# A change to a kernel

A Trainium2 kernel in raw Bass. Each change is traced through the code before it is run; then its result is given, and at the end why.

## The inputs

From the reference program:

~~~python
kernel_name = 'mk_adaln_d1_jaxref_r8_ff96c9'
~~~

The reference program's inputs, by name, type and shape:

~~~text
L0_attn_x: float32 [16, 256, 128]
L0_attn_w_q: float32 [128, 128]
L0_attn_w_k: float32 [128, 128]
L0_attn_w_v: float32 [128, 128]
L0_attn_w_o: float32 [128, 128]
L0_ffn_k0: bool [256, 512]
L0_ffn_k1: bool [512, 512]
L0_ffn_k2: bool [512, 128]
L0_ffn_s0: float32 []
L0_ffn_s1: float32 []
L0_ffn_s2: float32 []
L0_c: float32 [16, 128]
L0_wmod: float32 [128, 768]
~~~

## The kernel

This version passes the check below. Parts that the changes do not touch are left out, as marked.

~~~python
import concourse.bass as bass
from concourse import mybir
from contextlib import ExitStack
import numpy as np
BATCHES, SEQ, EMB, HEADS = 16, 256, 128, 16
HEAD_DIM = EMB // HEADS
HIDDEN = 512
LANES = 128
TILES = SEQ // LANES
PARTS = 3
PRODUCTS = [(0, 0), (0, 1), (0, 2), (1, 0), (1, 1), (2, 0)]
STACK = len(PRODUCTS) * HEAD_DIM
SCORE_ROWS = STACK + PARTS
MCOLS = PARTS * HEADS
RING = 4
# ... lines 16 to 21 left out
class Batch:
    def __init__(self, turn, k):
        self.turn, self.k = turn, k
        self.slot, self.pair = k % RING, k % 2
        self.known = k if isinstance(turn, int) else None
    def plus(self, d):
        return Batch(self.turn, self.k + d)
    def exists(self):
        return self.known is None or 0 <= self.known < BATCHES
    def number(self):
        return self.turn * RING + self.k
    def count(self, each, extra):
        return self.turn * (RING * each) + (self.k * each + extra)
    def in_slot(self, each):
        return self.turn * each + (self.k // RING + 1) * each
    def capped(self, ahead):
        n = self.count(1, ahead)
        return min(n, BATCHES) if isinstance(n, int) else n
def wait(engine, sem, value):
    if not isinstance(value, int) or value > 0:
        engine.wait_ge(sem, value)
def adaln_block(nc: bass.Bass, x, wq, wk, wv, wo, rope, eye, c_t, wmod, k0, k1, k2, scales, out):
# ... lines 44 to 48 left out
    with ctx:
        def sb(name, shape, dt=f32):
            return ctx.enter_context(nc.sbuf_tensor(name, shape, dt))
        def ps(name, shape):
            return ctx.enter_context(nc.psum_tensor(name, shape, f32))
        def sem(name):
            return ctx.enter_context(nc.semaphore(name))
        X = sb("X", [LANES, BATCHES, TILES, EMB])
        WQ = sb("WQ", [EMB, 2, EMB])
        WK = sb("WK", [EMB, 2, EMB])
        WV = sb("WV", [EMB, EMB])
        WO = sb("WO", [EMB, EMB])
        ROPE = sb("ROPE", [LANES, 2, 2 * SEQ])
        EYE = sb("EYE", [LANES, LANES])
        EYEB = sb("EYEB", [LANES, LANES], bf16)
        CT = sb("CT", [EMB, BATCHES])
        SILU = sb("SILU", [EMB, 3, BATCHES])
        WMOD = sb("WMOD", [EMB, 6 * EMB])
        MOD = sb("MOD", [EMB, 6, BATCHES])
        GATE = sb("GATE", [EMB, 4, 2, BATCHES])
        SCALE = sb("SCALE", [LANES, 3])
# ... lines 70 to 72 left out
        BN = sb("BN", [LANES, TILES, 6])
        MEANVAR = sb("MEANVAR", [LANES, 2, TILES, 2])
        CONST = sb("CONST", [LANES, 3, GROUP])
        LN = sb("LN", [LANES, 4, TILES])
        XH = sb("XH", [LANES, TILES, EMB])
        HT = sb("HT", [EMB, SEQ])
# ... lines 79 to 85 stand in the diff
        NREST = sb("NREST", [LANES, TILES, 2, HEADS // 2])
        NPART = sb("NPART", [LANES, TILES, LANES], bf16)
        MROW = sb("MROW", [MCOLS, SEQ], bf16)
        PT = sb("PT", [LANES, 2 * QUAD, TILES, SEQ])
        OTS = sb("OTS", [LANES, HEADS // QUAD, SEQ])
        RDEN = sb("RDEN", [LANES, TILES, HEADS])
        YN = sb("YN", [LANES, TILES, EMB])
        YT = sb("YT", [EMB, SEQ])
        OE = sb("OE", [EMB, SEQ])
        U0 = sb("U0", [EMB, 2, HIDDEN], u8)
        U1 = sb("U1", [LANES, BLOCKS, HIDDEN], u8)
        U2 = sb("U2", [LANES, BLOCKS, EMB], u8)
        W0 = sb("W0", [EMB, HIDDEN], f32r)
        W1 = sb("W1", [LANES, BLOCKS, HIDDEN], f32r)
        W2 = sb("W2", [LANES, BLOCKS, EMB], f32r)
# ... lines 101 to 103 left out
        FXH = sb("FXH", [LANES, GROUP, EMB])
        FH = sb("FH", [EMB, 2, SEQ])
        WDIFF = sb("WDIFF", [EMB, HIDDEN])
        FHHI = sb("FHHI", [EMB, 2 * SEQ], f32r)
        FHLO = sb("FHLO", [EMB, 2 * SEQ], f32r)
        HI = [sb(f"HI{n}", [LANES, BLOCKS, GROUP * LANES], f32r) for n in range(2)]
        LO = [sb(f"LO{n}", [LANES, BLOCKS, GROUP * LANES], f32r) for n in range(2)]
        FY = sb("FY", [EMB, 2, SEQ])
        OUT = sb("OUT", [LANES, GROUP, EMB])
        S1 = [ps(f"S1{n}", [LANES, TILES, SEQ]) for n in range(3)]
        S2 = [ps(f"S2{n}", [LANES, TILES, SEQ]) for n in range(2)]
        OT = ps("OT", [LANES, 2, SEQ])
        PA = ps("PA", [LANES, 2 * SEQ])
# ... lines 117 to 127 stand in the diff
        q_ready, k_ready, v_ready, v_copied = sem("q_ready"), sem("k_ready"), sem("v_ready"), sem("v_copied")
        turned_q, turned_k, sum_ready = sem("turned_q"), sem("turned_k"), sem("sum_ready")
        part1, rest_ready, part2, part3 = sem("part1"), sem("rest_ready"), sem("part2"), sem("part3")
        stack_ready = [sem(f"stack_ready{n}") for n in range(RING)]
        mrows_ready = [sem(f"mrows_ready{n}") for n in range(RING)]
        s1_ready, max_ready, mpart_step, mparts_ready = sem("s1_ready"), sem("max_ready"), sem("mpart_step"), sem("mparts_ready")
        mT_ready, mT_copied = sem("mT_ready"), sem("mT_copied")
        s2_ready, exp_ready, pv_ready, ot_copied = sem("s2_ready"), sem("exp_ready"), sem("pv_ready"), sem("ot_copied")
        y_turned, rden_ready, y_normed = sem("y_turned"), sem("rden_ready"), sem("y_normed")
        yT_ready, yT_copied, o_ready, o_gated = sem("yT_ready"), sem("yT_copied"), sem("o_ready"), sem("o_gated")
        o_turned, x1_ready = sem("o_turned"), sem("x1_ready")
        fw_ready = sem("fw_ready")
        f_bn, f_stats, f_ln_step, f_ln = sem("f_bn"), sem("f_stats"), sem("f_ln_step"), sem("f_ln")
        f_xhat, f_xT, f_hT, f_hhi, f_hlo = sem("f_xhat"), sem("f_xT"), sem("f_hT"), sem("f_hhi"), sem("f_hlo")
        sign_step, wdiff_ready = sem("sign_step"), sem("wdiff_ready")
        block_ready, hi_ready, lo_ready = sem("block_ready"), sem("hi_ready"), sem("lo_ready")
# ... lines 144 to 157 stand in the diff
            return FBANKS[f][:, :, :].rearrange("p a t -> p (a t)")
# ... lines 159 to 185 stand in the diff
                wait(sp, mT_copied, b.count(1, 1))
                for half in range(2):
                    row, n = 64 * half + STACK, PARTS * HEADS // 2
                    sp.dma_start(ST[b.slot][row:row + PARTS, :, 0, :],
                                 MROW[half * n:(half + 1) * n, :]).then_inc(mrows_ready[b.slot], 16)
            def whole_stack(b):
                for last, parts in enumerate((part1, part2, part3)):
                    stack(b, parts, last)
            def iteration(b):
                if b.plus(1).exists():
                    max_rows(b.plus(1))
                if b.plus(3).exists():
                    whole_stack(b.plus(3))
# ... lines 199 to 203 left out
            with sp.Fori(0, 3) as turn:
                for j in range(RING):
                    iteration(Batch(turn, 1 + j))
            for b in range(13, BATCHES):
                iteration(Batch(0, b))
            for g in range(GROUPS):
                sp.wait_ge(out_ready, g + 1)
                sp.dma_start(out_v[:, 2 * g:2 * g + 2, :, :], OUT[:, :, :]).then_inc(out_stored, 16)
            sp.wait_ge(out_stored, 16 * GROUPS)
        @block.gpsimd
# ... lines 214 to 222 stand in the diff
                wait(pool, stats_ready, b.count(1, 1))
                wait(pool, xhat_ready, b.count(1, 0))
                mv = MEANVAR[:, b.pair]
                pool.tensor_tensor(LN[:, 0, :], mv[:, :, 1], CONST[:, 1, 0:TILES], ALU.add).then_inc(ln_step, 1)
                wait(pool, ln_step, b.count(3, 1))
                pool.tensor_tensor(LN[:, 1, :], LN[:, 0, :], CONST[:, 0, 0:TILES], ALU.pow).then_inc(ln_step, 1)
                wait(pool, ln_step, b.count(3, 2))
                pool.tensor_tensor(LN[:, 2, :], mv[:, :, 0], LN[:, 1, :], ALU.mult).then_inc(ln_step, 1)
                wait(pool, ln_step, b.count(3, 3))
                pool.tensor_tensor(LN[:, 3, :], LN[:, 2, :], CONST[:, 2, 0:TILES], ALU.mult).then_inc(ln_ready, 1)
            def rotate_and_split(b):
                wait(pool, turned_k, b.count(1, 1))
# ... lines 235 to 263 stand in the diff
                    iteration(Batch(turn, 1 + j))
            pool.wait_ge(ffn_loaded, 48)
            pool.wait_ge(sign_step, 5)
            pool.tensor_scalar(W1[:, :, :], U1[:, :, :], SIGN2[:, 0, 1:2], SIGN2[:, 1, 1:2],
                               ALU.mult, ALU.add).then_inc(fw_ready, 1)
            pool.tensor_scalar(W2[:, :, :], U2[:, :, :], 2.0, -1.0, ALU.mult, ALU.add).then_inc(fw_ready, 1)
            def f_norm(g):
# ... lines 271 to 273 left out
                pool.tensor_tensor(FLN[:, 0, :], FMV[:, :, 1], CONST[:, 1, :], ALU.add).then_inc(f_ln_step, 1)
# ... lines 275 to 280 left out
            def h_low(g):
                pool.wait_ge(f_hhi, g + 1)
                pool.tensor_tensor(FHLO[:, :], FH[:, :, :].rearrange("p a t -> p (a t)"),
                                   FHHI[:, :].bitcast(f32), ALU.subtract).then_inc(f_hlo, 1)
            for g in range(2):
                f_norm(g)
                h_low(g)
            with pool.Fori(2, GROUPS) as g:
                f_norm(g)
# ... lines 290 to 296 stand in the diff
                wait(act, xT_ready, b.count(1, 0))
                for t in range(TILES):
                    ins = act.activation(XH[:, t, :], X[:, at(b), t, :], ACT.Identity,
                                         bias=LN[:, 3, t:t + 1], scale=LN[:, 1, t:t + 1])
                ins.then_inc(xhat_ready, 1)
            def at(b):
                return b.known if b.known is not None else bass.ds(b.number(), 1)
            def col(tile, j, b):
                n = b.number() if b.known is None else b.known
                return tile[:, j, bass.ds(n, 1)] if b.known is None else tile[:, j, n:n + 1]
# ... lines 307 to 322 stand in the diff
                if h % QUAD == 0:
                    wait(act, pv_ready, b.count(4, h // QUAD - 1))
                act.activation(PT[:, h % (2 * QUAD), :, :], S2[h % 2][:, :, :], ACT.Exp).then_inc(exp_ready, 1)
            def copy_ot(b, half):
                wait(act, pv_ready, b.count(4, 2 * half + 2))
                wait(act, y_turned, b.count(2, 0))
                act.activation(OTS[:, 2 * half:2 * half + 2, :], OT[:, :, :],
                               ACT.Copy).then_inc(ot_copied, 1)
            def copy_yt(b):
                wait(act, yT_ready, b.count(1, 1))
                wait(act, o_ready, b.count(1, 0))
                act.activation(YT[:, :], PB[:, 0:SEQ], ACT.Copy).then_inc(yT_copied, 1)
            def copy_mt(b):
                wait(act, mT_ready, b.count(1, 1))
                if b.k > 0 or b.known is None:
                    before = b.plus(-1)
                    wait(act, mrows_ready[before.slot], before.in_slot(32))
                act.activation(MROW[:, :], MT_PSUM[0:MCOLS, :], ACT.Copy).then_inc(mT_copied, 1)
# ... lines 341 to 346 stand in the diff
                for h in range(HEADS):
                    if b.exists():
                        exps(b, h)
# ... lines 350 to 356 stand in the diff
                    if b.plus(2).exists() and h == 2:
                        copy_v(b.plus(2))
                    if prep.exists():
                        if h == 3:
                            normalise(prep)
                        if h == 5:
                            modulate(prep)
                    if b.exists() and h == 9:
                        copy_ot(b, 0)
                    if b.known == BATCHES - 1 and h == 6:
# ... lines 367 to 378 stand in the diff
            with act.Fori(0, 3) as turn:
                for j in range(RING):
                    iteration(Batch(turn, 1 + j))
            for b in range(13, BATCHES - 1):
                iteration(Batch(0, b))
            def f_mod(g):
# ... lines 385 to 387 left out
                for u in range(2):
                    n = g * 2 + u
                    c = slice(n, n + 1) if isinstance(g, int) else bass.ds(n, 1)
                    ins = act.activation(FH[:, u, :], PA[:, u * SEQ:(u + 1) * SEQ], ACT.Identity,
                                         bias=MOD[:, 3, c], scale=MOD[:, 4, c])
# ... lines 393 to 417 left out
            last = Batch(0, BATCHES - 1)
# ... lines 419 to 430 left out
            with act.Fori(1, GROUPS - 1) as g:
                f_group(g, True)
# ... lines 433 to 446 stand in the diff
                if b.known is not None and b.known < 4:
                    dve.wait_ge(x_loaded[x_chunk(b.known)], 16)
                wait(dve, stats_ready, b.count(1, 0))
                wait(dve, ln_ready, b.count(1, -1))
                for t in range(TILES):
                    dve.bn_stats(BN[:, t, :], X[:, at(b), t, :]).then_inc(bn_ready, 1)
            def aggregate(b):
# ... lines 454 to 474 stand in the diff
                dve.wait_ge(sign_step, 2)
                dve.tensor_tensor(SIZE[:, 0:2], SCALE[:, 0:2], SIGN[:, :], ALU.mult)
                dve.tensor_scalar(SIGN2[:, 0, :], SIGN[:, :], 2.0, None, ALU.mult)
                dve.tensor_scalar(SIGN2[:, 1, :], SIGN[:, :], -1.0, None, ALU.mult).then_inc(sign_step, 1)
                dve.wait_ge(sign_step, 3)
                dve.tensor_scalar(SIZE[:, 2:3], SIZE[:, 0:1], SIZE[:, 1:2], 8.0, ALU.mult, ALU.mult).then_inc(sign_step, 1)
                dve.wait_ge(sign_step, 4)
                dve.tensor_tensor(SIZE[:, 3:4], SIZE[:, 2:3], SCALE[:, 2:3], ALU.mult).then_inc(sign_step, 1)
                dve.wait_ge(sign_step, 5)
                dve.tensor_scalar(MOD[:, 5, :], MOD[:, 5, :], SIZE[:, 3:4], None, ALU.mult).then_inc(mod_step, 1)
# ... lines 485 to 490 stand in the diff
                dve.tensor_tensor(TURNED[:, 1, :], PA[:, :], ROPE[:, 1, :], ALU.mult).then_inc(turned_k, 1)
            def maximum(b, h):
                wait(dve, s1_ready, b.count(HEADS, h + 1))
                if h == 0:
                    wait(dve, mparts_ready, b.count(1, -1))
                dve.tensor_reduce(NMAX[:, b.pair, :, h % 2, h // 2], S1[s1_bank(h)][:, :, :], AX.X, ALU.max,
                                  negate=True).then_inc(max_ready, 1)
            def split_max(b):
                wait(dve, max_ready, b.count(HEADS, HEADS))
                wait(dve, mT_ready, b.count(1, 0))
                if b.known == 0:
                    dve.wait_ge(ones_set, 1)
                nm = NMAX[:, b.pair]
                part = NPART[:, :, 0:MCOLS].rearrange("p t (a c n) -> p t a c n", a=2, c=PARTS)
                dve.tensor_copy(part[:, :, :, 0, :], nm).then_inc(mpart_step, 1)
                wait(dve, mpart_step, b.count(3, 1))
                dve.tensor_tensor(NREST[:, :, :, :], nm, part[:, :, :, 0, :], ALU.subtract).then_inc(mpart_step, 1)
# ... lines 508 to 510 left out
                dve.tensor_tensor(part[:, :, :, 2, :], NREST[:, :, :, :], part[:, :, :, 1, :],
                                  ALU.subtract).then_inc(mparts_ready, 1)
            def normalise_y(b, t):
# ... lines 514 to 517 left out
                dve.reciprocal(RDEN[:, t, :], y[:, :, HEAD_DIM]).then_inc(rden_ready, 1)
                wait(dve, rden_ready, b.count(2, t + 1))
                dve.tensor_tensor(YN[:, t, :].rearrange("p (h d) -> p h d", d=HEAD_DIM), y[:, :, 0:HEAD_DIM],
                                  RDEN[:, t, :].unsqueeze(2).to_broadcast([LANES, HEADS, HEAD_DIM]),
                                  ALU.mult).then_inc(y_normed, 1)
            def add_attention(b):
                wait(dve, o_turned, b.count(1, 1))
                xs = X[:, at(b), :, :] if b.known is not None else X[:, at(b), :, :].rearrange("p o t e -> p (o t) e")
                dve.tensor_tensor(xs, PB[:, 0:SEQ].rearrange("p (t e) -> p t e", t=TILES), xs,
                                  ALU.add).then_inc(x1_ready, 1)
            def iteration(b):
                tail, prep = b.plus(-1), b.plus(3)
                if prep.exists():
                    statistics(prep)
                for h in range(HEADS):
                    m = b.plus(1 + h // LEAD)
                    if prep.exists() and h == 0:
                        wait(dve, bn_ready, prep.count(TILES, TILES))
                    if m.exists():
                        maximum(m, (h + LEAD) % HEADS)
                    if prep.exists() and h == 0:
                        aggregate(prep)
# ... lines 540 to 555 stand in the diff
                        f_aggregate(1)
                    if b.known == BATCHES - 1 and h == 7:
# ... lines 558 to 566 stand in the diff
            def f_statistics(g):
                if not isinstance(g, int) or g > 0:
# ... lines 569 to 576 left out
            def f_normalise(g):
# ... lines 578 to 580 left out
                for t in range(GROUP):
                    ins = dve.tensor_scalar(FXH[:, t:t + 1, :], XF[:, tile_at(g, t), :], FLN[:, 1, t:t + 1],
                                            FLN[:, 3, t:t + 1], ALU.mult, ALU.add)
# ... lines 584 to 587 left out
            def low(g, layer, kb):
                dve.wait_ge(hi_ready, g * 8 + (4 * layer + kb + 1))
                dve.scalar_tensor_tensor(LO[layer][:, kb, :], layer_bank(g, layer, kb), 0.0, HI[layer][:, kb, :].bitcast(f32),
                                         ALU.max, ALU.subtract).then_inc(lo_ready, 1)
            def f_output(g):
# ... lines 593 to 595 left out
                dve.tensor_tensor(OUT[:, :, :], OT[:, :, :].rearrange("p a (t e) -> p (a t) e", e=EMB),
                                  XF[:, tile_at(g, 0, GROUP), :], ALU.add).then_inc(out_ready, 1)
            def f_group(g, ahead):
# ... lines 599 to 610 left out
                    f_aggregate(g + 2)
                low(g, 1, 3)
# ... lines 613 to 637 stand in the diff
                for j in range(RING):
                    iteration(Batch(turn, 1 + j))
            for b in range(13, BATCHES - 1):
# ... lines 641 to 643 left out
            dve.tensor_tensor(WDIFF[:, :], U0[:, 0, :], U0[:, 1, :], ALU.subtract).then_inc(wdiff_ready, 1)
            dve.wait_ge(wdiff_ready, 1)
            dve.tensor_scalar(W0[:, :], WDIFF[:, :], SIGN[:, 0:1], None, ALU.mult).then_inc(fw_ready, 1)
            last = Batch(0, BATCHES - 1)
# ... lines 648 to 659 left out
            dve.wait_ge(x1_ready, BATCHES - 1)
# ... lines 661 to 669 left out
            dve.wait_ge(x1_ready, BATCHES)
            with dve.Fori(1, GROUPS - 2) as g:
                f_group(g, 2)
            f_group(GROUPS - 2, 1)
            f_group(GROUPS - 1, 0)
# ... lines 675 to 690 stand in the diff
            def project(b, w, ready, free, free_at):
                wait(pe, free, free_at)
                for s in range(2):
# ... lines 694 to 703 stand in the diff
                base, n = 64 * (h % 2), h // 2
                if h == 0:
                    wait(pe, stack_ready[b.slot], b.in_slot(16 * STACK_DMAS))
                wait(pe, max_ready, b.count(HEADS, s1_bank_read(h)))
                rows = ST[b.slot][base:base + STACK, n, :, :]
                for t in range(TILES):
                    ins = pe.matmul(S1[s1_bank(h)][:, t, :], rows[:, 0, t * LANES:(t + 1) * LANES], rows[:, 1, :],
                                    start=True, stop=True)
# ... lines 712 to 720 stand in the diff
                                       NPART[:, t, :], EYEB[:, :])
                ins.then_inc(mT_ready, 1)
            def shifted_scores(b, h):
# ... lines 724 to 726 left out
                wait(pe, exp_ready, b.count(HEADS, h - 1))
                rows = ST[b.slot][base:base + SCORE_ROWS, n, :, :]
                for t in range(TILES):
                    ins = pe.matmul(S2[h % 2][:, t, :], rows[:, 1, t * LANES:(t + 1) * LANES], rows[:, 0, :],
                                    start=True, stop=True)
                ins.then_inc(s2_ready, 1)
# ... lines 733 to 739 stand in the diff
                    ins = pe.matmul(OT[32 * c:32 * c + 32, quad % 2, :], VS[b.slot][:, t, h, :],
                                    PT[:, h % (2 * QUAD), t, :], start=(t == 0), stop=(t == TILES - 1))
                if t == TILES - 1:
                    ins.then_inc(pv_ready, 1)
            def turn_y(b, t):
# ... lines 745 to 747 left out
                else:
                    wait(pe, y_normed, b.count(2, 1))
                for q in range(HEADS // QUAD):
                    ins = pe.transpose(PB[:, q * LANES:(q + 1) * LANES], OTS[:, q, t * LANES:(t + 1) * LANES], EYE[:, :])
# ... lines 752 to 758 stand in the diff
            def project_out(b):
# ... lines 760 to 769 stand in the diff
            def iteration(b):
                tail, prep = b.plus(-1), b.plus(3)
                for h in range(HEADS):
                    if b.exists():
                        shifted_scores(b, h)
                    m = b.plus(1 + h // LEAD)
                    if m.exists():
                        scores_for_max(m, (h + LEAD) % HEADS)
                    if tail.exists():
                        if h in (0, 1):
# ... lines 780 to 788 stand in the diff
                        if h == 15:
                            turn_out(tail)
                    if b.exists() and h in (4, 5, 8, 9, 12, 14):
                        weigh_values(b, (h - 4) // QUAD, int(h not in (4, 8, 12)))
                    if b.plus(2).exists() and h == 2:
                        project_v(b.plus(2))
                    if prep.exists():
                        if h == 5:
                            turn_x(prep)
                        if h == 7:
# ... lines 799 to 805 stand in the diff
                            pe.wait_ge(v_copied, BATCHES)
                            pe.wait_ge(o_gated, BATCHES - 2)
                            f_turn(0)
                        if h == 8:
                            pe.wait_ge(max_ready, HEADS * BATCHES)
# ... lines 811 to 815 left out
            def f_turn(g):
# ... lines 817 to 819 left out
                for t in range(GROUP):
                    ins = pe.transpose(PA[:, t * LANES:(t + 1) * LANES], FXH[:, t, :], EYE[:, :])
# ... lines 822 to 853 left out
            def f_turn_back(g):
# ... lines 855 to 857 left out
                for t in range(GROUP):
                    ins = pe.transpose(OT[:, t // 2, (t % 2) * LANES:(t % 2 + 1) * LANES],
                                       FY[:, t // 2, (t % 2) * LANES:(t % 2 + 1) * LANES], EYE[:, :])
                ins.then_inc(y_back, 1)
            def f_group(g, more):
# ... lines 863 to 867 left out
                f_layer1(g, 2)
                f_layer1(g, 3)
# ... lines 870 to 886 stand in the diff
            iteration(Batch(0, 0))
            with pe.Fori(0, 3) as turn:
                for j in range(RING):
                    iteration(Batch(turn, 1 + j))
            for b in range(13, BATCHES - 1):
                iteration(Batch(0, b))
            last = Batch(0, BATCHES - 1)
# ... lines 894 to 896 left out
            pe.wait_ge(exp_ready, HEADS * BATCHES)
            pe.wait_ge(o_gated, BATCHES - 1)
# ... lines 899 to 910 left out
            pe.wait_ge(x1_ready, BATCHES)
            f_layer2(0)
            pe.wait_ge(o_gated, BATCHES)
# ... lines 914 to 962 left out
~~~

## The check

Each version is built for the chip and then run in the instruction-level simulator with its race detector on. The run must end, and the outputs must be finite and agree with the reference within bounds. A version can fail by a data race, a semaphore race, a deadlock, NaN or inf, wrong values, a read of memory that it has not written, or a refusal by the build. The simulator fills memory that was never written with NaN and refuses most reads of bytes that still belong to an earlier tile.

## Change 1, to the kernel above

~~~diff
--- before.py
+++ after.py
@@ -79,7 +79,7 @@
         TURNED = sb("TURNED", [LANES, 2, 2 * SEQ])
         QK = sb("QK", [LANES, 2, SEQ])
         REST = sb("REST", [LANES, 2, SEQ])
-        QKP = sb("QKP", [LANES, 2, PARTS, SEQ], bf16)
+        QKP = [sb(f"QKP{n}", [LANES, 2, PARTS, SEQ], bf16) for n in range(2)]
         ST = [sb(f"ST{r}", [LANES, HEADS // 2, 2, SEQ], bf16) for r in range(RING)]
         VS = [sb(f"VS{r}", [LANES, TILES, HEADS, 32]) for r in range(RING)]
         NMAX = sb("NMAX", [LANES, 2, TILES, 2, HEADS // 2])
@@ -117,11 +117,12 @@
         PB = ps("PB", [LANES, 2 * SEQ])
         MT_PSUM = PB[:, 0:SEQ // 2].bitcast(bf16)
         FBANKS = S1 + S2
-        x_loaded = [sem(f"x_loaded{n}") for n in range(4)]
-        w_loaded = sem("w_loaded")
+        x_loaded = [sem(f"x_loaded{n}") for n in range(5)]
+        eye_loaded, wqk_loaded, wv_loaded, wo_loaded = sem("eye_loaded"), sem("wqk_loaded"), sem("wv_loaded"), sem("wo_loaded")
+        gates_loaded = sem("gates_loaded")
         mod_loaded = sem("mod_loaded")
         ffn_loaded = sem("ffn_loaded")
-        ones_set, eyeb_set = sem("ones_set"), sem("eyeb_set")
+        ones_set, row_ones_set, eyeb_set = sem("ones_set"), sem("row_ones_set"), sem("eyeb_set")
         c_exp, silu_step, mod_ready, mod_step = sem("c_exp"), sem("silu_step"), sem("mod_ready"), sem("mod_step")
         bn_ready, stats_ready, ln_step, ln_ready = sem("bn_ready"), sem("stats_ready"), sem("ln_step"), sem("ln_ready")
         xhat_ready, xT_ready, hT_ready = sem("xhat_ready"), sem("xT_ready"), sem("hT_ready")
@@ -144,14 +145,14 @@
         y_ready, y_gated, y_back, out_ready, out_stored = (sem("y_ready"), sem("y_gated"), sem("y_back"),
                                                            sem("out_ready"), sem("out_stored"))
         STACK_DMAS = 2 * len(PRODUCTS)
-        X_CHUNKS = [0, 1, 4, 8, 16]
+        X_CHUNKS = [0, 1, 2, 4, 8, 16]
         def s1_bank(h):
             return 1 if h == HEADS - 1 else h % 3
         def s1_bank_read(h):
             before = [g for g in range(h - HEADS, h) if s1_bank(g % HEADS) == s1_bank(h)]
             return before[-1] + 1
         def x_chunk(b):
-            return max(n for n in range(4) if X_CHUNKS[n] <= b)
+            return max(n for n in range(5) if X_CHUNKS[n] <= b)
         def layer_bank(g, layer, f):
             if layer == 0:
                 f = (1, 2, 0, 1)[f] if isinstance(g, int) and g == 0 else (4, 0, 1, 2)[f]
@@ -159,27 +160,32 @@
         block = ctx.enter_context(nc.Block())
         @block.sync
         def _(sp):
-            for n in range(4):
+            def load_x(n):
                 sp.dma_start(X[:, X_CHUNKS[n]:X_CHUNKS[n + 1]], x_v[:, X_CHUNKS[n]:X_CHUNKS[n + 1]]).then_inc(x_loaded[n], 16)
-                if n == 0:
-                    sp.dma_start(CT[:, :], c_t).then_inc(mod_loaded, 16)
-                    sp.dma_start(WMOD[:, :], wmod).then_inc(mod_loaded, 16)
-                    sp.dma_start(SCALE[:, :], scales.to_broadcast([LANES, 3])).then_inc(mod_loaded, 16)
-                    sp.dma_start(EYE[:, :], eye).then_inc(w_loaded, 16)
-                    for dst, src in ((WQ, wq), (WK, wk), (ROPE, rope)):
-                        sp.dma_start(dst[:, :, :], src).then_inc(w_loaded, 16)
-                    for dst, src in ((WV, wv), (WO, wo)):
-                        sp.dma_start(dst[:, :], src).then_inc(w_loaded, 16)
+            load_x(0)
+            sp.dma_start(CT[:, :], c_t).then_inc(mod_loaded, 16)
+            sp.dma_start(WMOD[:, 0:2 * EMB], wmod[:, 0:2 * EMB]).then_inc(mod_loaded, 16)
+            sp.dma_start(EYE[:, :], eye).then_inc(eye_loaded, 16)
+            for dst, src in ((WQ, wq), (WK, wk), (ROPE, rope)):
+                sp.dma_start(dst[:, :, :], src).then_inc(wqk_loaded, 16)
+            load_x(1)
+            sp.dma_start(WV[:, :], wv).then_inc(wv_loaded, 16)
+            sp.dma_start(WMOD[:, 2 * EMB:6 * EMB], wmod[:, 2 * EMB:6 * EMB]).then_inc(gates_loaded, 16)
+            sp.dma_start(SCALE[:, :], scales.to_broadcast([LANES, 3])).then_inc(gates_loaded, 16)
+            load_x(2)
+            sp.dma_start(WO[:, :], wo).then_inc(wo_loaded, 16)
+            load_x(3)
+            load_x(4)
             sp.dma_start(U0[:, :, :], k0.rearrange("(s p) n -> p s n", s=2)).then_inc(ffn_loaded, 16)
             sp.dma_start(U1[:, :, :], k1.rearrange("(s p) n -> p s n", s=BLOCKS)).then_inc(ffn_loaded, 16)
             sp.dma_start(U2[:, :, :], k2.rearrange("(s p) n -> p s n", s=BLOCKS)).then_inc(ffn_loaded, 16)
             def stack(b, parts, last):
                 wait(sp, parts, b.count(1, 1))
                 if b.known is not None and b.known < RING and last == 0:
-                    sp.wait_ge(ones_set, b.known + 1)
+                    sp.wait_ge(row_ones_set, b.known + 1)
                 for j, (qp, kp) in enumerate(PRODUCTS):
                     for half in range(2 if max(qp, kp) == last else 0):
-                        row, src = 64 * half + HEAD_DIM * j, QKP[64 * half:64 * half + 64, :, :, :]
+                        row, src = 64 * half + HEAD_DIM * j, QKP[b.pair][64 * half:64 * half + 64, :, :, :]
                         src = src.rearrange("p a c t -> p (a c) t")[:, qp:PARTS + kp + 1:PARTS + kp - qp, :]
                         sp.dma_start(ST[b.slot][row:row + HEAD_DIM, :, :, :], src).then_inc(stack_ready[b.slot], 16)
             def max_rows(b):
@@ -214,9 +220,7 @@
         def _(pool):
             for n, value in enumerate((-0.5, EPS, -1.0)):
                 pool.memset(CONST[:, n, :], value)
-            pool.memset(NPART[:, :, :], 0.0)
             def constants(r):
-                pool.memset(ST[r][:, :, 1, :], 1.0)
                 pool.memset(VS[r][:, :, :, HEAD_DIM + 1:32], 0.0)
                 pool.memset(VS[r][:, :, :, HEAD_DIM:HEAD_DIM + 1], 1.0).then_inc(ones_set, 1)
             def layer_norm(b):
@@ -235,29 +239,45 @@
                 wait(pool, part3, b.count(1, 0))
                 pool.tensor_tensor(QK[:, :, :], TURNED[:, :, 0:SEQ], TURNED[:, :, SEQ:2 * SEQ],
                                    ALU.add).then_inc(sum_ready, 1)
-                if b.k > 0 or b.known is None:
-                    before = b.plus(-1)
+                first_part(b)
+                wait(pool, sum_ready, b.count(1, 1))
+                wait(pool, part1, b.count(1, 1))
+                second_part(b)
+                pool.tensor_tensor(REST[:, :, :], QK[:, :, :], QKP[b.pair][:, :, 0, :], ALU.subtract).then_inc(rest_ready, 1)
+                wait(pool, rest_ready, b.count(1, 1))
+                wait(pool, part2, b.count(1, 1))
+                pool.tensor_tensor(QKP[b.pair][:, :, 2, :], REST[:, :, :], QKP[b.pair][:, :, 1, :],
+                                   ALU.subtract).then_inc(part3, 1)
+            def first_part(b):
+                if b.k > 1 or b.known is None:
+                    before = b.plus(-2)
                     wait(pool, stack_ready[before.slot], before.in_slot(16 * STACK_DMAS))
                 wait(pool, s2_ready, b.count(HEADS, -(RING - 1) * HEADS))
-                pool.tensor_tensor(QKP[:, :, 0, :], TURNED[:, :, 0:SEQ], TURNED[:, :, SEQ:2 * SEQ],
+                pool.tensor_tensor(QKP[b.pair][:, :, 0, :], TURNED[:, :, 0:SEQ], TURNED[:, :, SEQ:2 * SEQ],
                                    ALU.add).then_inc(part1, 1)
-                wait(pool, sum_ready, b.count(1, 1))
-                wait(pool, part1, b.count(1, 1))
-                pool.tensor_tensor(QKP[:, :, 1, :], QK[:, :, :], QKP[:, :, 0, :], ALU.subtract).then_inc(part2, 1)
-                pool.tensor_tensor(REST[:, :, :], QK[:, :, :], QKP[:, :, 0, :], ALU.subtract).then_inc(rest_ready, 1)
-                wait(pool, rest_ready, b.count(1, 1))
-                wait(pool, part2, b.count(1, 1))
-                pool.tensor_tensor(QKP[:, :, 2, :], REST[:, :, :], QKP[:, :, 1, :], ALU.subtract).then_inc(part3, 1)
+            def second_part(b):
+                pool.tensor_tensor(QKP[b.pair][:, :, 1, :], QK[:, :, :], QKP[b.pair][:, :, 0, :],
+                                   ALU.subtract).then_inc(part2, 1)
             def iteration(b):
                 if b.plus(3).exists():
                     layer_norm(b.plus(3))
                     rotate_and_split(b.plus(3))
+            pool.memset(NPART[:, :, :], 0.0)
             constants(0)
             pool.wait_ge(ones_set, 1)
-            for n in range(3):
+            for n in range(2):
                 layer_norm(Batch(0, n))
                 constants(n + 1)
-                rotate_and_split(Batch(0, n))
+            constants(3)
+            for n in range(2):
+                pool.wait_ge(turned_k, n + 1)
+                first_part(Batch(0, n))
+                pool.wait_ge(sum_ready, n + 1)
+                pool.wait_ge(part1, n + 1)
+                second_part(Batch(0, n))
+                if n == 0:
+                    layer_norm(Batch(0, 2))
+            rotate_and_split(Batch(0, 2))
             iteration(Batch(0, 0))
             with pool.Fori(0, 3) as turn:
                 for j in range(RING):
@@ -290,7 +310,7 @@
                 h_low(g)
         @block.scalar
         def _(act):
-            act.wait_ge(mod_loaded, 48)
+            act.wait_ge(mod_loaded, 32)
             act.activation(SILU[:, 0, :], CT[:, :], ACT.Exp, scale=-1.0).then_inc(c_exp, 1)
             def normalise(b):
                 wait(act, ln_ready, b.count(1, 1))
@@ -307,16 +327,17 @@
             def modulate(b):
                 wait(act, xT_ready, b.count(1, 1))
                 if b.known == 0:
-                    act.wait_ge(mod_step, 6)
+                    act.wait_ge(mod_step, 2)
                 act.activation(HT[:, :], PA[:, 0:SEQ], ACT.Identity, bias=col(MOD, 0, b),
                                scale=col(MOD, 1, b)).then_inc(hT_ready, 1)
             def copy_v(b):
                 wait(act, v_ready, b.count(1, 1))
+                bank = OT[:, :, :].rearrange("p a t -> p (a t)") if b.known in (0, 1) else PA
                 wait(act, pv_ready, b.count(4, -4 * (RING - 1)))
                 if b.known is not None and b.known < RING:
                     act.wait_ge(ones_set, b.known + 1)
                 act.activation(VS[b.slot][:, :, :, 0:HEAD_DIM],
-                               PA[:, 0:SEQ].rearrange("p (t h d) -> p t h d", t=TILES, h=HEADS),
+                               bank[:, 0:SEQ].rearrange("p (t h d) -> p t h d", t=TILES, h=HEADS),
                                ACT.Copy).then_inc(v_copied, 1)
             def exps(b, h):
                 wait(act, s2_ready, b.count(HEADS, h + 1))
@@ -341,6 +362,8 @@
             def gate(b):
                 wait(act, o_ready, b.count(1, 1))
                 wait(act, o_turned, b.count(1, 0))
+                if b.known == 0:
+                    act.wait_ge(mod_step, 8)
                 act.activation(OE[:, :], PA[:, 0:SEQ], ACT.Identity, scale=col(MOD, 2, b)).then_inc(o_gated, 1)
             def iteration(b):
                 tail, prep = b.plus(-1), b.plus(3)
@@ -350,7 +373,7 @@
                     if tail.exists():
                         if h == 1:
                             copy_ot(tail, 1)
-                        if h == 11:
+                        if h == 8:
                             copy_yt(tail)
                         if h == 13:
                             gate(tail)
@@ -367,12 +390,13 @@
                         f_mod(0)
                     if b.known == BATCHES - 1 and h in (9, 10, 12, 14):
                         f_relu(0, 0, (9, 10, 12, 14).index(h))
-                    if b.plus(1).exists() and h == 9:
+                    if b.plus(1).exists() and h == 11:
                         copy_mt(b.plus(1))
+            normalise(Batch(0, 0))
             for n in range(3):
-                normalise(Batch(0, n))
                 modulate(Batch(0, n))
                 if n < 2:
+                    normalise(Batch(0, n + 1))
                     copy_v(Batch(0, n))
             copy_mt(Batch(0, 0))
             iteration(Batch(0, 0))
@@ -433,14 +457,14 @@
             f_group(GROUPS - 1, False)
         @block.vector
         def _(dve):
+            for r in range(RING - 1):
+                dve.memset(ST[r][:, :, 1, :], 1.0).then_inc(row_ones_set, 1)
             dve.wait_ge(c_exp, 1)
             dve.tensor_scalar(SILU[:, 1, :], SILU[:, 0, :], 1.0, None, ALU.add).then_inc(silu_step, 1)
             dve.wait_ge(silu_step, 1)
             dve.reciprocal(SILU[:, 2, :], SILU[:, 1, :]).then_inc(silu_step, 1)
             dve.wait_ge(silu_step, 2)
             dve.tensor_tensor(SILU[:, 0, :], SILU[:, 2, :], CT[:, :], ALU.mult).then_inc(silu_step, 1)
-            dve.wait_ge(w_loaded, 96)
-            dve.tensor_copy(EYEB[:, :], EYE[:, :]).then_inc(eyeb_set, 1)
             def at(b):
                 return b.known if b.known is not None else bass.ds(b.number(), 1)
             def statistics(b):
@@ -454,21 +478,25 @@
                 for t in range(TILES):
                     ins = dve.bn_aggr(MEANVAR[:, b.pair, t, :], BN[:, t, :])
                 ins.then_inc(stats_ready, 1)
+            def modulation_first():
+                dve.wait_ge(mod_ready, 1)
+                dve.tensor_copy(MOD[:, 0, :], PB[:, 0:BATCHES]).then_inc(mod_step, 1)
+                dve.tensor_scalar(MOD[:, 1, :], PB[:, BATCHES:2 * BATCHES], 1.0, None, ALU.add).then_inc(mod_step, 1)
             def modulation():
-                dve.wait_ge(mod_ready, 1)
-                dve.tensor_copy(MOD[:, :, :], PB[:, 0:6 * BATCHES].rearrange("p (j b) -> p j b", j=6)).then_inc(mod_step, 1)
-                dve.wait_ge(mod_step, 1)
-                dve.tensor_scalar(MOD[:, 1:5:3, :], MOD[:, 1:5:3, :], 1.0, None, ALU.add)
+                dve.wait_ge(mod_ready, 2)
+                dve.tensor_copy(MOD[:, 2:6, :], PB[:, 2 * BATCHES:6 * BATCHES].rearrange("p (j b) -> p j b", j=4)).then_inc(mod_step, 1)
+                dve.wait_ge(mod_step, 3)
+                dve.tensor_scalar(MOD[:, 4, :], MOD[:, 4, :], 1.0, None, ALU.add)
                 dve.tensor_scalar(GATE[:, 0], MOD[:, 2:6:3, :], -1.0, None, ALU.mult)
                 dve.tensor_scalar(GATE[:, 1], MOD[:, 2:6:3, :], 0.0, 2.0, ALU.is_ge, ALU.mult).then_inc(mod_step, 1)
-                dve.wait_ge(mod_step, 2)
+                dve.wait_ge(mod_step, 4)
                 dve.tensor_tensor(GATE[:, 2], MOD[:, 2:6:3, :], GATE[:, 0], ALU.max).then_inc(mod_step, 1)
-                dve.wait_ge(mod_step, 3)
+                dve.wait_ge(mod_step, 5)
                 dve.tensor_scalar(GATE[:, 3], GATE[:, 2], 0.25, None, ALU.max)
                 dve.tensor_scalar(GATE[:, 0], GATE[:, 1], -1.0, None, ALU.add).then_inc(mod_step, 1)
-                dve.wait_ge(mod_step, 4)
+                dve.wait_ge(mod_step, 6)
                 dve.tensor_tensor(MOD[:, 2:6:3, :], GATE[:, 0], GATE[:, 3], ALU.mult).then_inc(mod_step, 1)
-                dve.wait_ge(mod_step, 5)
+                dve.wait_ge(mod_step, 7)
                 dve.tensor_scalar(SIGN[:, :], SCALE[:, 0:2], 0.0, 2.0, ALU.is_ge, ALU.mult).then_inc(sign_step, 1)
                 dve.wait_ge(sign_step, 1)
                 dve.tensor_scalar(SIGN[:, :], SIGN[:, :], -1.0, None, ALU.add).then_inc(sign_step, 1)
@@ -485,6 +513,8 @@
             def turn_q(b):
                 wait(dve, q_ready, b.count(1, 1))
                 wait(dve, part1, b.count(1, 0))
+                if b.known in (1, 2):
+                    dve.wait_ge(sum_ready, b.known)
                 dve.tensor_tensor(TURNED[:, 0, :], PA[:, :], ROPE[:, 0, :], ALU.mult).then_inc(turned_q, 1)
             def turn_k(b):
                 wait(dve, k_ready, b.count(1, 1))
@@ -540,16 +570,16 @@
                     if tail.exists():
                         if h == 3:
                             normalise_y(tail, 0)
-                        if h == 6:
+                        if h == 5:
                             normalise_y(tail, 1)
                         if h == 15:
                             add_attention(tail)
                     if prep.exists():
                         if h == 7:
                             turn_q(prep)
-                        if h == 10:
+                        if h == 11:
                             turn_k(prep)
-                    if b.plus(1).exists() and h == 8:
+                    if b.plus(1).exists() and h == 9:
                         split_max(b.plus(1))
                     if b.known == BATCHES - 1 and h == 5:
                         dve.wait_ge(f_bn, 2)
@@ -558,9 +588,6 @@
                         h_high(0)
                     if b.known == BATCHES - 1 and h in (9, 10, 12, 14):
                         low(0, 0, (9, 10, 12, 14).index(h))
-            def prepare(b):
-                turn_q(b)
-                turn_k(b)
             def tile_at(g, t, n=1):
                 return slice(g * GROUP + t, g * GROUP + t + n) if isinstance(g, int) else bass.ds(g * GROUP + t, n)
             XF = X[:, :, :, :].rearrange("p b t e -> p (b t) e")
@@ -613,25 +640,53 @@
                 if ahead > 0:
                     for kb in range(BLOCKS):
                         low(g + 1, 0, kb)
-            statistics(Batch(0, 0))
-            dve.wait_ge(bn_ready, TILES * 1)
-            aggregate(Batch(0, 0))
+            def sum_parts(b):
+                wait(dve, turned_k, b.count(1, 1))
+                wait(dve, part2, b.count(1, 0))
+                dve.tensor_tensor(QK[:, :, :], TURNED[:, :, 0:SEQ], TURNED[:, :, SEQ:2 * SEQ],
+                                  ALU.add).then_inc(sum_ready, 1)
+            def rest_part(b):
+                wait(dve, sum_ready, b.count(1, 1))
+                wait(dve, part1, b.count(1, 1))
+                wait(dve, part3, b.count(1, 0))
+                dve.tensor_tensor(REST[:, :, :], QK[:, :, :], QKP[b.pair][:, :, 0, :], ALU.subtract).then_inc(rest_ready, 1)
+            def third_part(b):
+                wait(dve, rest_ready, b.count(1, 1))
+                wait(dve, part2, b.count(1, 1))
+                dve.tensor_tensor(QKP[b.pair][:, :, 2, :], REST[:, :, :], QKP[b.pair][:, :, 1, :],
+                                  ALU.subtract).then_inc(part3, 1)
+            def measure(b):
+                statistics(b)
+                dve.wait_ge(bn_ready, TILES * (b.known + 1))
+                aggregate(b)
+            first, second, third = (Batch(0, n) for n in range(3))
+            measure(first)
+            modulation_first()
+            dve.wait_ge(wqk_loaded, 48)
+            measure(second)
+            turn_q(first)
+            turn_k(first)
+            sum_parts(first)
+            turn_q(second)
+            rest_part(first)
+            measure(third)
+            third_part(first)
+            turn_k(second)
+            sum_parts(second)
+            turn_q(third)
+            rest_part(second)
+            third_part(second)
+            turn_k(third)
             modulation()
-            statistics(Batch(0, 1))
-            dve.wait_ge(bn_ready, TILES * 2)
-            aggregate(Batch(0, 1))
-            prepare(Batch(0, 0))
-            statistics(Batch(0, 2))
-            dve.wait_ge(bn_ready, TILES * 3)
-            aggregate(Batch(0, 2))
-            prepare(Batch(0, 1))
+            dve.wait_ge(eye_loaded, 16)
+            dve.tensor_copy(EYEB[:, :], EYE[:, :]).then_inc(eyeb_set, 1)
+            dve.memset(ST[RING - 1][:, :, 1, :], 1.0).then_inc(row_ones_set, 1)
             for h in range(HEADS):
                 maximum(Batch(0, 0), h)
             split_max(Batch(0, 0))
-            prepare(Batch(0, 2))
             for h in range(LEAD):
                 maximum(Batch(0, 1), h)
-            for n in range(4):
+            for n in range(5):
                 dve.wait_ge(x_loaded[n], 16)
             iteration(Batch(0, 0))
             with dve.Fori(0, 3) as turn:
@@ -675,16 +730,21 @@
             f_output(GROUPS - 1)
         @block.tensor
         def _(pe):
-            pe.wait_ge(mod_loaded, 48)
+            def modulation(js):
+                for j in js:
+                    ins = pe.matmul(PB[:, j * BATCHES:(j + 1) * BATCHES], WMOD[:, j * EMB:(j + 1) * EMB],
+                                    SILU[:, 0, :], start=True, stop=True)
+                ins.then_inc(mod_ready, 1)
+            pe.wait_ge(mod_loaded, 32)
             pe.wait_ge(silu_step, 3)
-            for j in range(6):
-                ins = pe.matmul(PB[:, j * BATCHES:(j + 1) * BATCHES], WMOD[:, j * EMB:(j + 1) * EMB],
-                                SILU[:, 0, :], start=True, stop=True)
-            ins.then_inc(mod_ready, 1)
-            pe.wait_ge(w_loaded, 96)
+            modulation((0, 1))
+            pe.wait_ge(eye_loaded, 16)
             def turn_x(b):
                 wait(pe, xhat_ready, b.count(1, 1))
-                wait(pe, v_copied, b.count(1, 0))
+                if b.known in (0, 1, 2):
+                    wait(pe, turned_k, b.known)
+                else:
+                    wait(pe, v_copied, b.count(1, 0))
                 for t in range(TILES):
                     ins = pe.transpose(PA[:, t * LANES:(t + 1) * LANES], XH[:, t, :], EYE[:, :])
                 ins.then_inc(xT_ready, 1)
@@ -694,10 +754,15 @@
                     ins = pe.matmul(PA[:, s * SEQ:(s + 1) * SEQ], w[:, s, :], HT[:, :], start=True, stop=True)
                 ins.then_inc(ready, 1)
             def project_v(b):
-                wait(pe, turned_k, b.count(1, 1))
-                wait(pe, o_gated, b.count(1, -3))
+                if b.known in (0, 1):
+                    bank = OT[:, :, :].rearrange("p a t -> p (a t)")
+                    wait(pe, v_copied, b.known)
+                else:
+                    bank = PA
+                    wait(pe, turned_k, b.count(1, 1))
+                    wait(pe, o_gated, b.count(1, -3))
                 for t in range(TILES):
-                    ins = pe.matmul(PA[:, t * LANES:(t + 1) * LANES], HT[:, t * LANES:(t + 1) * LANES],
+                    ins = pe.matmul(bank[:, t * LANES:(t + 1) * LANES], HT[:, t * LANES:(t + 1) * LANES],
                                     WV[:, :], start=True, stop=True)
                 ins.then_inc(v_ready, 1)
             def scores_for_max(b, h):
@@ -712,9 +777,9 @@
                 ins.then_inc(s1_ready, 1)
             def turn_max(b):
                 wait(pe, mparts_ready, b.count(1, 1))
-                wait(pe, y_normed, b.count(2, -2))
+                wait(pe, yT_copied, b.count(1, -1))
                 if b.known == 0:
-                    pe.wait_ge(mod_step, 1)
+                    pe.wait_ge(mod_step, 3)
                     pe.wait_ge(eyeb_set, 1)
                 for t in range(TILES):
                     ins = pe.transpose(MT_PSUM[:, t * LANES:(t + 1) * LANES],
@@ -733,7 +798,7 @@
             def weigh_values(b, quad, t):
                 if t == 0:
                     wait(pe, exp_ready, b.count(HEADS, QUAD * quad + QUAD))
-                    wait(pe, v_copied, b.count(1, 1))
+                    wait(pe, v_copied, 2 if b.known == 0 else b.count(1, 1))
                     wait(pe, ot_copied, b.count(2, quad // 2))
                 for c in range(QUAD):
                     h = QUAD * quad + c
@@ -752,7 +817,6 @@
                 ins.then_inc(y_turned, 1)
             def turn_y_back(b):
                 wait(pe, y_normed, b.count(2, 2))
-                wait(pe, mT_copied, b.capped(3))
                 for t in range(TILES):
                     ins = pe.transpose(PB[:, t * LANES:(t + 1) * LANES], YN[:, t, :], EYE[:, :])
                 ins.then_inc(yT_ready, 1)
@@ -760,10 +824,12 @@
                 wait(pe, yT_copied, b.count(1, 1))
                 wait(pe, v_copied, b.capped(4))
                 wait(pe, turned_k, b.capped(5))
+                if b.known == 0:
+                    pe.wait_ge(wo_loaded, 16)
                 pe.matmul(PA[:, 0:SEQ], WO[:, :], YT[:, :], start=True, stop=True).then_inc(o_ready, 1)
             def turn_out(b):
                 wait(pe, o_gated, b.count(1, 1))
-                wait(pe, yT_copied, b.count(1, 1))
+                wait(pe, mT_copied, b.capped(3))
                 for t in range(TILES):
                     ins = pe.transpose(PB[:, t * LANES:(t + 1) * LANES], OE[:, t * LANES:(t + 1) * LANES], EYE[:, :])
                 ins.then_inc(o_turned, 1)
@@ -780,9 +846,9 @@
                             weigh_values(tail, 3, h)
                         if h == 3:
                             turn_y(tail, 0)
-                        if h == 6:
+                        if h == 5:
                             turn_y(tail, 1)
-                        if h == 11:
+                        if h == 8:
                             turn_y_back(tail)
                         if h == 13:
                             project_out(tail)
@@ -799,7 +865,7 @@
                             project(prep, WQ, q_ready, hT_ready, prep.count(1, 1))
                         if h == 10:
                             project(prep, WK, k_ready, turned_q, prep.count(1, 1))
-                    if b.plus(1).exists() and h == 9:
+                    if b.plus(1).exists() and h == 11:
                         turn_max(b.plus(1))
                     if b.known == BATCHES - 1:
                         if h == 4:
@@ -870,17 +936,21 @@
                 if more:
                     f_layer0(g + 1)
                 f_layer2(g)
-            def prepare(b):
+            for b in (Batch(0, n) for n in range(3)):
                 turn_x(b)
+                if b.known == 0:
+                    pe.wait_ge(wqk_loaded, 48)
                 project(b, WQ, q_ready, hT_ready, b.count(1, 1))
                 project(b, WK, k_ready, turned_q, b.count(1, 1))
-            prepare(Batch(0, 0))
-            project_v(Batch(0, 0))
-            prepare(Batch(0, 1))
-            project_v(Batch(0, 1))
+                if b.known == 0:
+                    pe.wait_ge(wv_loaded, 16)
+                if b.known < 2:
+                    project_v(b)
+                if b.known == 0:
+                    pe.wait_ge(gates_loaded, 32)
+                    modulation((2, 3, 4, 5))
             for h in range(HEADS):
                 scores_for_max(Batch(0, 0), h)
-            prepare(Batch(0, 2))
             turn_max(Batch(0, 0))
             for h in range(LEAD):
                 scores_for_max(Batch(0, 1), h)
~~~

### Trace

1. The hunks in order.
 - QKP becomes two buffers indexed by `b.pair`, 3072 more bytes per partition. Its users are SP, Pool and DVE.
 - `w_loaded` splits into `eye_loaded`, `wqk_loaded`, `wv_loaded` and `wo_loaded`. `gates_loaded` and `row_ones_set` are new, and X comes in five chunks.
 - SP loads in a new order; its stacks wait on `row_ones_set` and read `QKP[b.pair]`.
 - Pool: the ST memsets leave, `first_part`/`second_part` are split out, and there is a new prologue.
 - ACT: `mod_loaded` 32, `mod_step` 2; `copy_v` reads OT for batches 0 and 1; `gate` waits 8 if `b.known == 0`; copy_yt moves to h8, copy_mt to h11.
 - DVE: ST memsets, modulation in two halves, a `sum_ready` wait in turn_q, moved h positions, a prologue that does part of Pool's work.
 - PE: two-part modulation into PB, changed PA, OT and PB waits, WO guarded by `if b.known == 0`, moved positions, a new prologue.

2. QKP pairs. Batches 0 and 1 skip the stack wait. Batch 2 waits `stack_ready[0]` at 16*12 = 192, all twelve DMAs of batch 0. A middle trip, turn 1 with k = 4 (batch 8), has before k = 2: slot 2, 192 + 192*1 = 384, batches 2 and 6. Batch 15 waits for batch 13. Since RING is even, `k % 2` stays consistent across turns. Reuse of QKP closes.

3. ST ones. DVE writes r = 0, 1, 2 first and slot 3 before the maxima; SP waits `row_ones_set` known+1. Batch 3 is reached from `iteration(Batch(0, 0))` with known 3, so it waits for 4. Every slot is covered before its first DMA.

4. Modulation in PB. PE writes columns 0:32 and `mod_ready` becomes 1; DVE reads them and `mod_step` becomes 2. Could the second matmuls hit the bank while DVE reads? PE passes `project(b, WQ...)` on `hT_ready` 1 first, which follows ACT's `mod_step` 2, so no. The second half gives `mod_ready` 2, the copy gives 3, then 4, 5, 6, 7 and finally 8 for MOD 5. `turn_max(0)` waits `mod_step` 3, after the last PB read. SCALE and the WMOD tail are covered by PE's `gates_loaded` 32 ahead of `mod_ready` 2.

5. Prologue by hand. DVE: measure 0, q0, k0, `sum_parts` (sum_ready 1), then q1 needing part1 1 and sum_ready 1. Pool reaches `first_part(0)` after layer_norm 0 and 1; the second needs xhat_ready 1, which ACT gives from ln_ready 1. PE's turn_x(1) needs xhat_ready 2 and turned_k 1. Pool's layer_norm(2) needs stats_ready 3, from `measure(third)`, which waits on ln_ready 1 and follows rest_part(first). No cycle appears. QK is overwritten by `sum_parts(second)` after part2 1 and DVE's own earlier rest_part. Pool's `rotate_and_split(2)` waits part3 2, hence DVE is finished with QK and REST. The two-engine increments of sum_ready, rest_ready and part3 are ordered by that same wait.

6. OT as a V bank. `project_v(0)` then `project_v(1)` behind v_copied 1. The first `weigh_values` runs with known 0 and waits v_copied 2, so ACT's reads are over. PA for turn_x(1) and (2) waits turned_k 1 and 2, its last readers. HT is rewritten only after the next xT_ready, which PE issues behind project_v. These hold.

7. PB in steady state. Order in iteration b: turn_y at h3 and h5, turn_y_back h8, turn_max(b+1) h11, turn_out h15. turn_max's `b.count(1, -1)` gives b, the tail's yT_copied. turn_out's `capped(3)` gives b+2, the mT copy of b+1. For iteration 1 there is no earlier turn_out: does turn_y(0) hit PB while copy_mt(1) reads? ACT issues copy_mt(1) at h11 of iteration 0, before copy_ot(0, 1), and ScalarE is strict FIFO by the Trainium skill's PSUM page. The exact wait of turn_y is left out; nothing printed breaks it.

8. The `b.known == 0` guards. `gate(tail)` and `project_out(tail)` take `tail = b.plus(-1)`. In `iteration(Batch(0, 0))` the tail has known -1 and does not exist. Batch 0 is the tail of iteration 1, which is issued by `with pe.Fori(0, 3) as turn` as `Batch(turn, 1)`. Its plus(-1) is `Batch(turn, 0)`, and `self.known = k if isinstance(turn, int) else None` makes known None. Both guards are therefore false at build time. Tails of the later static iterations are 12 and up.

9. Does the missing `mod_step` 8 hurt? gate(0) waits o_ready 1, which rests on yT_copied, y_normed and so on a DVE instruction issued long after `modulation()`. VectorE is FIFO, and MOD 2 was waited for at step 7. That one closes.

10. Does the missing `wo_loaded` 16 hurt? The removed `pe.wait_ge(w_loaded, 96)` used to cover WO. The only wait on `wo_loaded` is the dead guard; no other printed or added line waits on it. The matmul `pe.matmul(PA[:, 0:SEQ], WO[:, :], YT...)` in trip 0 waits yT_copied, v_copied and turned_k, none raised by that DMA. DVE waits x_loaded 3 and 4, issued after WO on the same SP queue. Could these order it? The Trainium skill's DMA page says that completion is not FIFO per issuing engine and that the completion semaphore is the ordering available. So the DMA's write and PE's read of WO stay unordered. By time WO has most likely landed, so values need not be wrong.

11. Weighing. Buffers, PSUM banks, counts and the prologue chain hold on the printed lines. The fault is the never-issued WO wait, present on every schedule for a happens-before detector. The forecast is a data race on WO between its load and the first output projection; the remaining doubt is a detector that accepts queue order through the later X chunks.

Verdict before the run: it fails with a data race (chance of passing: 20 in 100).

### Result

The version passed the check.

## Why change 1 passed

A near version failed with a semaphore race:

~~~text
SemaphoreRace: SP (I-61) increments semaphore 107:mod_loaded from 32 to 48 and is not ordered after Activation (I-545)'s wait for it >= 32, which can be met by SP (I-53) (incremented it to 16), SP (I-54) (incremented it to 32) and also by SP (I-54) (incremented it to 32) and this update: on hardware the wait may pass after either.
~~~

From that version to this one (the hunks that bear on the fault; 2 others are left out):

~~~diff
--- before.py
+++ after.py
@@ -119,5 +119,6 @@
         FBANKS = S1 + S2
         x_loaded = [sem(f"x_loaded{n}") for n in range(5)]
-        eye_loaded, w_loaded = sem("eye_loaded"), sem("w_loaded")
+        eye_loaded, wqk_loaded, wv_loaded, wo_loaded = sem("eye_loaded"), sem("wqk_loaded"), sem("wv_loaded"), sem("wo_loaded")
+        gates_loaded = sem("gates_loaded")
         mod_loaded = sem("mod_loaded")
         ffn_loaded = sem("ffn_loaded")
@@ -167,11 +168,11 @@
             sp.dma_start(EYE[:, :], eye).then_inc(eye_loaded, 16)
             for dst, src in ((WQ, wq), (WK, wk), (ROPE, rope)):
-                sp.dma_start(dst[:, :, :], src).then_inc(w_loaded, 16)
+                sp.dma_start(dst[:, :, :], src).then_inc(wqk_loaded, 16)
             load_x(1)
-            sp.dma_start(WV[:, :], wv).then_inc(w_loaded, 16)
-            sp.dma_start(WMOD[:, 2 * EMB:6 * EMB], wmod[:, 2 * EMB:6 * EMB]).then_inc(mod_loaded, 16)
-            sp.dma_start(SCALE[:, :], scales.to_broadcast([LANES, 3])).then_inc(mod_loaded, 16)
+            sp.dma_start(WV[:, :], wv).then_inc(wv_loaded, 16)
+            sp.dma_start(WMOD[:, 2 * EMB:6 * EMB], wmod[:, 2 * EMB:6 * EMB]).then_inc(gates_loaded, 16)
+            sp.dma_start(SCALE[:, :], scales.to_broadcast([LANES, 3])).then_inc(gates_loaded, 16)
             load_x(2)
-            sp.dma_start(WO[:, :], wo).then_inc(w_loaded, 16)
+            sp.dma_start(WO[:, :], wo).then_inc(wo_loaded, 16)
             load_x(3)
             load_x(4)
@@ -272,9 +273,9 @@
                 pool.wait_ge(turned_k, n + 1)
                 first_part(Batch(0, n))
-                if n == 0:
-                    layer_norm(Batch(0, 2))
                 pool.wait_ge(sum_ready, n + 1)
                 pool.wait_ge(part1, n + 1)
                 second_part(Batch(0, n))
+                if n == 0:
+                    layer_norm(Batch(0, 2))
             rotate_and_split(Batch(0, 2))
             iteration(Batch(0, 0))
@@ -667,8 +670,8 @@
             turn_q(second)
             rest_part(first)
+            measure(third)
             third_part(first)
             turn_k(second)
             sum_parts(second)
-            measure(third)
             turn_q(third)
             rest_part(second)
@@ -823,5 +826,5 @@
                 wait(pe, turned_k, b.capped(5))
                 if b.known == 0:
-                    pe.wait_ge(w_loaded, 80)
+                    pe.wait_ge(wo_loaded, 16)
                 pe.matmul(PA[:, 0:SEQ], WO[:, :], YT[:, :], start=True, stop=True).then_inc(o_ready, 1)
             def turn_out(b):
@@ -937,11 +940,13 @@
                 turn_x(b)
                 if b.known == 0:
-                    pe.wait_ge(w_loaded, 64)
+                    pe.wait_ge(wqk_loaded, 48)
                 project(b, WQ, q_ready, hT_ready, b.count(1, 1))
                 project(b, WK, k_ready, turned_q, b.count(1, 1))
+                if b.known == 0:
+                    pe.wait_ge(wv_loaded, 16)
                 if b.known < 2:
                     project_v(b)
                 if b.known == 0:
-                    pe.wait_ge(mod_loaded, 64)
+                    pe.wait_ge(gates_loaded, 32)
                     modulation((2, 3, 4, 5))
             for h in range(HEADS):
~~~

The result is a pass. The near version kept the late WMOD columns and SCALE on `mod_loaded`. SP issues those loads without a wait, so the increment from 32 to 48 (I-61) was ordered neither after ACT's wait for 32 (I-545) nor after the increments which that wait counted. The rule behind the message: a wait must not be meetable by an uncounted increment that is ordered neither after it nor after the increments it counted. Here `mod_loaded` receives only CT and the first WMOD columns, 32 in all. The later pair raises `gates_loaded` to 32, which PE awaits before `modulation((2, 3, 4, 5))`. `w_loaded` is split likewise: its wait for 64 had WO's increment to 80 behind it (likely the same fault, not reported).

The weakest access is PE's first read of WO, because the `wo_loaded` guard is never emitted. DVE waits for every `x_loaded[n]` before `iteration(Batch(0, 0))`, and the chain through `y_normed` and `yT_copied` reaches that matmul. The last X chunk is issued after WO on SP. The DMA page says each engine's increment lands only after every earlier write from that engine. Both transfers span 128 partitions, so likely k = 16, and the full 16 then covers WO. Queue order alone does not order a later write after WO's write, so the route rests on that increment; whether the detector accepts it is open, and the message does not show it.

The trace in hindsight. Step 10 went wrong. It found correctly that `if b.known == 0` is dead for `Batch(turn, 0)`, and found the later X loads, but then used "completion is not FIFO per issuing engine" as if it covered every shape. The page's example is a later k = 1 DMA after a k = 16 one. Its preceding sentence, on the strongly ordered increment, was not applied. `X` and `WO` both have 128 partitions, and `for n in range(5): dve.wait_ge(x_loaded[n], 16)` was printed, so this route through the increments could be traced. The page still advises waiting on the DMA's own semaphore; this pass proves nothing about the chip.

Step 11 called the race certain for a happens-before detector while naming the doubt that undid it. No step checked each split semaphore's total against its waits, which is the near version's fault. Step 5's absence of a cycle is right. In the near order, Pool's `layer_norm(Batch(0, 2))` preceded `second_part`, while DVE reached `measure(third)` only after waits for part2: a likely deadlock, which the message does not report.

To carry over. When loads are split into early and late groups, check that each later increment on the same semaphore is ordered after the early wait or after the increments it counts. Where a load's own wait is missing, check whether the completion increments of a later full-width DMA from the same engines are awaited on the path to the reader, before calling it a race; the shared queue alone does not order a read or a write after the load's write.
